# A change to a kernel

A Trainium2 kernel in raw Bass. Each change is traced through the code before it is run; then its result is given, and at the end why.

## The inputs

From the reference program:

~~~python
kernel_name = 'mk_flamingo_gated_d1_seqx_r8_7c5b67'
~~~

The reference program's inputs, by name, type and shape:

~~~text
x: float32 [4, 256, 256]
ctx_1024: float32 [4, 256, 128]
g_xattn: float32 [1]
g_ffn: float32 [1]
L0_xattn_Wq: float32 [128, 128]
L0_xattn_bq: float32 [128]
L0_xattn_Wk: float32 [128, 128]
L0_xattn_bk: float32 [128]
L0_ffn_w_gating: float32 [2, 256, 1024]
L0_ffn_w_linear: float32 [1024, 256]
~~~

## The kernel

This version passes the check below.

~~~python
from contextlib import ExitStack
import concourse.bass as bass
from concourse import mybir
F32 = mybir.dt.float32
F16 = mybir.dt.float16
BF16 = mybir.dt.bfloat16
FP8 = mybir.dt.float8e4
U16 = mybir.dt.uint16
I32 = mybir.dt.int32
ALU = mybir.AluOpType
ACT = mybir.ActivationFunctionType
AX_X = mybir.AxisListType.X
P = 128
ACT_SCALE = 2.0 ** -8
ROUND_TO_E4M3 = 1.5 * 2.0 ** 30
WL_SLOPE = 2.0 ** 20 - 4
WL_OFFSET = 2.0 ** 14
def flamingo_block(nc, params_ctxT, x, xT, w_gating, w_linear, out):
    B, _, LT, D = x.shape
    KC, L = xT.shape[2], xT.shape[3]
    C = params_ctxT.shape[0]
    NPAR = 2 * C + 4
    NWG, _, _, _, WCOLS = w_gating.shape
    HT = w_linear.shape[1]
    assert L == LT * P and D == KC * P and C == P and 2 * L == 512
    JC = WCOLS // P
    GB = 2
    G = B // GB
    TOK = GB * L
    TT = TOK // P
    NAP = 3
    NAQ = 5
    LAG = 3
    EPS = 1e-5
    WLC = 1
    WARM_UP = 6
    CTX_CUTS = ((0, 1), (1, 2), (2, 4))
    SPLIT = 4
    STEPS = [divmod(n, HT) + (0, GB) for n in range(G * HT - SPLIT)]
    STEPS += [(G - 1, j, i, i + 1) for i in range(GB) for j in range(HT - SPLIT, HT)]
    S = len(STEPS)
    X_AFTER = (3, 6)
    ctx = ExitStack()
    with ctx:
        def sb(name, shape, dt):
            return ctx.enter_context(nc.sbuf_tensor(name, shape, dt))
        def sem(name):
            return ctx.enter_context(nc.semaphore(name))
        par = sb("par", [P, NPAR + B * L], F32)
        wqT, wkT = par[:, 0:P], par[:, P:2 * P]
        bq, bk = par[:, 2 * P:2 * P + 1], par[:, 2 * P + 1:2 * P + 2]
        gates = par[:, 2 * P + 2:2 * P + 4]
        cT = par[:, NPAR:]
        x_sb = sb("x_sb", [P, B, LT, D], F32)
        xT_sb = sb("xT_sb", [P, B, KC, L], F32)
        wg8 = sb("wg8", [P, NWG, KC, 2, WCOLS], FP8)
        wl32 = sb("wl32", [P, HT, D], F32)
        wl_exp = sb("wl_exp", [P, HT, D], F32)
        wl_big = sb("wl_big", [P, HT, D], F32)
        wl_sum = sb("wl_sum", [P, HT, D], F32)
        wl_q = sb("wl_q", [P, HT, D], BF16)
        idle = sb("idle", [P, TOK], BF16)
        table = sb("table", [P, 1], F32)
        ident = sb("ident", [P, P], F32)
        neg_half = sb("neg_half", [P, B, LT], F32)
        tg = sb("tg", [P, 2], F32)
        ntg = sb("ntg", [P, 1], F32)
        yscale = sb("yscale", [P, 1], F32)
        qT = sb("qT", [P, B * L], F32)
        kT = sb("kT", [P, B * L], F32)
        nmax = sb("nmax", [P, B, LT], F32)
        esum = sb("esum", [P, B, LT], F32)
        rsum = sb("rsum", [P, B, LT], F32)
        e = sb("e", [P, B, LT, L], F32)
        attn = sb("attn", [P, B, LT, L], F32)
        attnT = sb("attnT", [P, B, KC, D], F32)
        st1 = sb("st1", [P, B, LT, 6], F32)
        mv1 = sb("mv1", [P, B, LT, 2], F32)
        ve1 = sb("ve1", [P, B, LT], F32)
        r1 = sb("r1", [P, B, LT], F32)
        s1 = sb("s1", [P, B, LT], F32)
        nr1 = sb("nr1", [P, B, LT], F32)
        nms1 = sb("nms1", [P, B, LT], F32)
        xs = sb("xs", [P, B, LT, D], F32)
        x2 = sb("x2", [P, B, LT, D], F32)
        st2 = sb("st2", [P, B, LT, 6], F32)
        mv2 = sb("mv2", [P, B, LT, 2], F32)
        ve2 = sb("ve2", [P, B, LT], F32)
        r2 = sb("r2", [P, B, LT], F32)
        nm2 = sb("nm2", [P, B, LT], F32)
        nmr2 = sb("nmr2", [P, B, LT], F32)
        xh = sb("xh", [P, B, LT, D], F32)
        xq = sb("xq", [P, B // GB, KC, TOK], FP8)
        gl = sb("gl", [P, 2, TOK], BF16)
        ap = sb("ap", [P, NAP, TOK], F16)
        aq = sb("aq", [P, NAQ, TOK], F16)
        ys = sb("ys", [P, B, LT, D], F32)
        yo = sb("yo", [P, B, LT, D], F32)
        bank = [ctx.enter_context(nc.psum_tensor(f"bank{i}", [P, 512], F32)) for i in range(8)]
        def halves(t):
            return t[:, :].rearrange("p (a c) -> p a c", a=2)
        q_b = [bank[0], bank[1]]
        k_b = [bank[7], bank[5]]
        enrg = bank[2:6]
        turn_b = [bank[6], bank[1]]
        pv_b = [bank[7], bank[0]]
        gate_b = bank[2:4]
        up_b = bank[4:6]
        y_b = [bank[0:2], bank[6:8]]
        x2_b = [bank[6], bank[1], bank[6], bank[7]]
        s_ctx = [sem(f"s_ctx{c}") for c in range(len(CTX_CUTS))]
        s_x = [sem(f"s_x{b}") for b in range(B)]
        s_xT = [sem(f"s_xT{b}") for b in range(B)]
        s_wg = [sem(f"s_wg{c}") for c in range(NWG)]
        s_wl = [sem(f"s_wl{h}") for h in range(2)]
        ident_zero = sem("ident_zero")
        ident_ready = sem("ident_ready")
        consts_ready = sem("consts_ready")
        gates_ready = sem("gates_ready")
        yscale_ready = sem("yscale_ready")
        idle_ready = sem("idle_ready")
        ntg_ready = sem("ntg_ready")
        q_done = sem("q_done")
        k_done = sem("k_done")
        q_ready = sem("q_ready")
        k_ready = sem("k_ready")
        energy_done = sem("energy_done")
        max_ready = sem("max_ready")
        exp_ready = sem("exp_ready")
        rsum_ready = sem("rsum_ready")
        attn_ready = sem("attn_ready")
        pool_attn_ready = sem("pool_attn_ready")
        attn_turned = sem("attn_turned")
        attnT_ready = sem("attnT_ready")
        pv_done = sem("pv_done")
        st1_ready = sem("st1_ready")
        mv1_ready = sem("mv1_ready")
        ve1_ready = sem("ve1_ready")
        r1_ready = sem("r1_ready")
        nr1_ready = sem("nr1_ready")
        s1_ready = sem("s1_ready")
        nms1_ready = sem("nms1_ready")
        xs_ready = sem("xs_ready")
        act_xs_ready = sem("act_xs_ready")
        x2_ready = sem("x2_ready")
        st2_ready = sem("st2_ready")
        mv2_ready = sem("mv2_ready")
        ve2_ready = sem("ve2_ready")
        wl_exp_ready = sem("wl_exp_ready")
        wl_big_ready = sem("wl_big_ready")
        wl_sum_ready = sem("wl_sum_ready")
        wl_q_ready = sem("wl_q_ready")
        r2_ready = sem("r2_ready")
        nm2_ready = sem("nm2_ready")
        nmr2_ready = sem("nmr2_ready")
        xh_ready = sem("xh_ready")
        act_xh_ready = sem("act_xh_ready")
        xh_turned = sem("xh_turned")
        xq_ready = sem("xq_ready")
        gate_done = sem("gate_done")
        up_done = sem("up_done")
        gelu_ready = sem("gelu_ready")
        prod_ready = sem("prod_ready")
        aq_ready = sem("aq_ready")
        ffn2_done = sem("ffn2_done")
        scaled_ready = sem("scaled_ready")
        pool_y_ready = sem("pool_y_ready")
        y_ready = sem("y_ready")
        s_out = sem("s_out")
        def last_step(b):
            return max(s for s, (g, _, i0, i1) in enumerate(STEPS) if GB * g + i0 <= b < GB * g + i1)
        block = ctx.enter_context(nc.Block())
        @block.sync
        def _(sp):
            for c, (b0, b1) in enumerate(CTX_CUTS):
                cols = slice(NPAR + b0 * L if b0 else 0, NPAR + b1 * L)
                sp.dma_start(par[:, cols], params_ctxT[:, cols]).then_inc(s_ctx[c], 16)
            for b in range(B):
                sp.dma_start(x_sb[:, b], x[b]).then_inc(s_x[b], 16)
            def load_w_linear(h):
                half = slice(h * HT // 2, (h + 1) * HT // 2)
                sp.dma_start(wl32[:, half], w_linear[:, half]).then_inc(s_wl[h], 16)
            load_w_linear(0)
            for b in range(B):
                sp.dma_start(xT_sb[:, b], xT[b]).then_inc(s_xT[b], 16)
            load_w_linear(1)
            for k in range(GB * LT):
                b, t = divmod(k, LT)
                sp.wait_ge(pool_y_ready, k + 1)
                sp.dma_start(out[b, :, t], yo[:, b, t]).then_inc(s_out, 16)
            sp.wait_ge(pool_y_ready, GB * LT + 1)
            sp.dma_start(out[2, :, 1], yo[:, 2, 1]).then_inc(s_out, 16)
            sp.wait_ge(y_ready, 1)
            sp.dma_start(out[2, :, 0], yo[:, 2, 0]).then_inc(s_out, 16)
            for t in range(LT):
                sp.wait_ge(y_ready, t + 2)
                sp.dma_start(out[3, :, t], yo[:, 3, t]).then_inc(s_out, 16)
            sp.wait_ge(s_out, 16 * B * LT)
        @block.gpsimd
        def _(pool):
            nc.gpsimd.memset(neg_half[:, :, :], -0.5).then_inc(consts_ready, 1)
            nc.gpsimd.memset(ident[:, :], 0.0).then_inc(ident_zero, 1)
            pool.wait_ge(ident_zero, 1)
            nc.gpsimd.affine_select(out=ident[:, :], in_=ident[:, :], compare_op=ALU.not_equal, fill=1.0,
                                    base=0, pattern=[[-1, P]], channel_multiplier=1).then_inc(ident_ready, 1)
            def load_w_gating(c):
                pool.dma_start(wg8[:, c], w_gating[c]).then_inc(s_wg[c], 16)
            def shift_x(b):
                pool.wait_ge(nms1_ready, 1)
                for t in range(LT):
                    nc.gpsimd.tensor_scalar(xs[:, b, t], x_sb[:, b, t], 1.0, nms1[:, b, t:t + 1], ALU.mult,
                                            ALU.add).then_inc(xs_ready, 1)
            def scales1():
                pool.wait_ge(mv1_ready, LT * B)
                nc.gpsimd.tensor_scalar(ve1[:, :, :], mv1[:, :, :, 1], EPS, None, ALU.add).then_inc(ve1_ready, 1)
                pool.wait_ge(ve1_ready, 1)
                nc.gpsimd.tensor_tensor(r1[:, :, :], ve1[:, :, :], neg_half[:, :, :], ALU.pow).then_inc(r1_ready, 1)
                pool.wait_ge(r1_ready, 1)
                pool.wait_ge(ntg_ready, 1)
                nc.gpsimd.tensor_scalar(nr1[:, :, :], r1[:, :, :], ntg[:, 0:1], None, ALU.mult).then_inc(nr1_ready, 1)
                nc.gpsimd.tensor_scalar(s1[:, :, :], r1[:, :, :], tg[:, 0:1], None, ALU.mult).then_inc(s1_ready, 1)
                pool.wait_ge(nr1_ready, 1)
                nc.gpsimd.tensor_tensor(nms1[:, :, :], nr1[:, :, :], mv1[:, :, :, 0], ALU.mult).then_inc(nms1_ready, 1)
            def rstd2(b):
                pool.wait_ge(ve2_ready, b + 1)
                nc.gpsimd.tensor_tensor(r2[:, b], ve2[:, b], neg_half[:, 0], ALU.pow).then_inc(r2_ready, 1)
                if b >= 2:
                    pool.wait_ge(r2_ready, b + 1)
                    pool.wait_ge(nm2_ready, b - 1)
                    nc.gpsimd.tensor_tensor(nmr2[:, b], nm2[:, b], r2[:, b], ALU.mult).then_inc(nmr2_ready, 1)
            def normalise(b):
                pool.wait_ge(rsum_ready, b + 1)
                for t in range(LT):
                    nc.gpsimd.tensor_scalar(attn[:, b, t], e[:, b, t], rsum[:, b, t:t + 1], 1.0, ALU.mult,
                                            ALU.mult).then_inc(pool_attn_ready, 1)
            def add_residual(k):
                b, t = divmod(k, LT)
                pool.wait_ge(scaled_ready, b + 1)
                nc.gpsimd.tensor_tensor(yo[:, b, t], ys[:, b, t], x2[:, b, t], ALU.add).then_inc(pool_y_ready, 1)
            def wl_tile(t, c):
                return t[:, c * WLC:(c + 1) * WLC].rearrange("p j d -> p (j d)")
            def wl_constant(c):
                pool.wait_ge(wl_exp_ready, 2 * c * WLC // HT + 1)
                nc.gpsimd.tensor_scalar(wl_tile(wl_big, c), wl_tile(wl_exp, c), WL_SLOPE, WL_OFFSET, ALU.mult,
                                        ALU.add).then_inc(wl_big_ready, 1)
            def wl_up(c):
                pool.wait_ge(wl_big_ready, c + 1)
                nc.gpsimd.tensor_tensor(wl_tile(wl_sum, c), wl_tile(wl_big, c), wl_tile(wl32, c),
                                        ALU.add).then_inc(wl_sum_ready, 1)
            def wl_down(c):
                pool.wait_ge(wl_sum_ready, c + 1)
                nc.gpsimd.tensor_tensor(wl_tile(wl_q, c), wl_tile(wl_sum, c), wl_tile(wl_big, c),
                                        ALU.subtract).then_inc(wl_q_ready, 1)
            def round_wl(c):
                wl_constant(c)
                wl_up(c)
                wl_down(c)
            pool.wait_ge(s_ctx[1], 16)
            for c in range(NWG):
                load_w_gating(c)
            pool.wait_ge(consts_ready, 1)
            scales1()
            shift_x(0)
            shift_x(1)
            wl_constant(0)
            normalise(B - 1)
            wl_up(0)
            rstd2(0)
            wl_down(0)
            wl_constant(1)
            rstd2(1)
            wl_up(1)
            wl_down(1)
            round_wl(2)
            rstd2(2)
            round_wl(3)
            round_wl(4)
            rstd2(3)
            for c in range(5, HT // WLC):
                round_wl(c)
            for k in range(LT * GB):
                add_residual(k)
            pool.wait_ge(scaled_ready, GB + 1)
            nc.gpsimd.tensor_tensor(yo[:, 2, 1], ys[:, 2, 1], x2[:, 2, 1], ALU.add).then_inc(pool_y_ready, 1)
        @block.scalar
        def _(act):
            act.wait_ge(s_ctx[0], 16)
            nc.scalar.activation(tg[:, :], gates, ACT.Tanh).then_inc(gates_ready, 1)
            def q_out(b):
                act.wait_ge(q_done, b + 1)
                nc.scalar.activation(qT[:, b * L:(b + 1) * L], q_b[b % 2][:, 0:L], ACT.Identity,
                                     bias=bq).then_inc(q_ready, 1)
            def k_out(b):
                act.wait_ge(k_done, b + 1)
                nc.scalar.activation(kT[:, b * L:(b + 1) * L], k_b[b % 2][:, 0:L], ACT.Identity,
                                     bias=bk).then_inc(k_ready, 1)
            def exps(b):
                act.wait_ge(max_ready, b + 1)
                for t in range(LT):
                    nc.scalar.activation(e[:, b, t], halves(enrg[b])[:, t], ACT.Exp,
                                         bias=nmax[:, b, t:t + 1],
                                         accum_out=esum[:, b, t:t + 1]).then_inc(exp_ready, 1)
            def attn_out(b):
                act.wait_ge(attn_turned, b + 1)
                nc.scalar.copy(attnT[:, b].rearrange("p k d -> p (k d)"), turn_b[b % 2][:, :]).then_inc(attnT_ready, 1)
            def shift_x(b):
                act.wait_ge(nms1_ready, 1)
                for t in range(LT):
                    nc.scalar.activation(xs[:, b, t], x_sb[:, b, t], ACT.Identity,
                                         bias=nms1[:, b, t:t + 1]).then_inc(act_xs_ready, 1)
            def norm2(b):
                act.wait_ge(nmr2_ready, b - 1)
                for t in range(LT):
                    nc.scalar.activation(xh[:, b, t], x2[:, b, t], ACT.Identity, bias=nmr2[:, b, t:t + 1],
                                         scale=r2[:, b, t:t + 1]).then_inc(act_xh_ready, 1)
            def xq_out(b):
                act.wait_ge(xh_turned, b + 1)
                g, o = b // GB, (b % GB) * L
                nc.scalar.activation(xq[:, g, :, o:o + L], halves(x2_b[b]), ACT.Copy,
                                     saturate=False).then_inc(xq_ready, 1)
            def gelu(s):
                _, _, i0, i1 = STEPS[s]
                toks = slice(i0 * L, i1 * L)
                act.wait_ge(gate_done, s + 1)
                if s >= 2:
                    act.wait_ge(prod_ready, s - 1)
                nc.scalar.activation(gl[:, s % 2, toks], gate_b[s % 2][:, toks],
                                     ACT.Gelu_apprx_tanh).then_inc(gelu_ready, 1)
            def scale_out(b):
                g, i = divmod(b, GB)
                act.wait_ge(ffn2_done, last_step(b) + 1)
                if b == 0:
                    act.wait_ge(yscale_ready, 1)
                nc.scalar.activation(ys[:, b].rearrange("p t d -> p (t d)"), y_b[g][i][:, :], ACT.Copy,
                                     scale=yscale[:, 0:1]).then_inc(scaled_ready, 1)
            q_out(0)
            k_out(0)
            q_out(1)
            k_out(1)
            q_out(2)
            k_out(2)
            exps(0)
            q_out(3)
            k_out(3)
            exps(1)
            attn_out(0)
            exps(2)
            exps(3)
            attn_out(1)
            attn_out(2)
            nc.scalar.activation(table[:, :], tg[:, 0:1], ACT.Gelu_apprx_tanh)
            shift_x(2)
            attn_out(3)
            shift_x(3)
            xq_out(0)
            xq_out(1)
            for s in range(S):
                if s == S - 1:
                    act.wait_ge(ffn2_done, last_step(2) + 1)
                    nc.scalar.activation(ys[:, 2, 1], halves(y_b[1][0])[:, 1], ACT.Copy,
                                         scale=yscale[:, 0:1]).then_inc(scaled_ready, 1)
                gelu(s)
                if s == X_AFTER[0] - 2:
                    norm2(2)
                if s == X_AFTER[1] - 2:
                    norm2(3)
                if s == X_AFTER[0]:
                    xq_out(2)
                if s == X_AFTER[1]:
                    xq_out(3)
                if s == HT + LAG:
                    scale_out(0)
                if s == HT + LAG + 1:
                    scale_out(1)
        @block.vector
        def _(dve):
            def stats1(b):
                dve.wait_ge(s_x[b], 16)
                for t in range(LT):
                    nc.vector.bn_stats(st1[:, b, t], x_sb[:, b, t]).then_inc(st1_ready, 1)
                for t in range(LT):
                    dve.wait_ge(st1_ready, LT * b + t + 1)
                    nc.vector.bn_aggr(mv1[:, b, t], st1[:, b, t]).then_inc(mv1_ready, 1)
            def row_max(b):
                dve.wait_ge(energy_done, b + 1)
                nc.vector.tensor_reduce(nmax[:, b], halves(enrg[b]), AX_X, ALU.max,
                                        negate=True).then_inc(max_ready, 1)
            def invert_sum(b):
                dve.wait_ge(exp_ready, LT * (b + 1))
                nc.vector.reciprocal(rsum[:, b], esum[:, b]).then_inc(rsum_ready, 1)
            def normalise(b):
                invert_sum(b)
                dve.wait_ge(rsum_ready, b + 1)
                for t in range(LT):
                    nc.vector.tensor_scalar(attn[:, b, t], e[:, b, t], rsum[:, b, t:t + 1], None,
                                            ALU.mult).then_inc(attn_ready, 1)
            def add_attention(b):
                dve.wait_ge(pv_done, b + 1)
                dve.wait_ge(s1_ready, 1)
                if b < 2:
                    dve.wait_ge(xs_ready, LT * (b + 1))
                else:
                    dve.wait_ge(act_xs_ready, LT * (b - 1))
                for t in range(LT):
                    nc.vector.scalar_tensor_tensor(x2[:, b, t], halves(pv_b[b % 2])[:, t], s1[:, b, t:t + 1], xs[:, b, t],
                                                   ALU.mult, ALU.add).then_inc(x2_ready, 1)
            def stats2(b, t):
                dve.wait_ge(x2_ready, LT * b + t + 1)
                nc.vector.bn_stats(st2[:, b, t], x2[:, b, t]).then_inc(st2_ready, 1)
            def moments2(b):
                for t in range(LT):
                    dve.wait_ge(st2_ready, LT * b + t + 1)
                    nc.vector.bn_aggr(mv2[:, b, t], st2[:, b, t]).then_inc(mv2_ready, 1)
                dve.wait_ge(mv2_ready, LT * (b + 1))
                nc.vector.tensor_scalar(ve2[:, b], mv2[:, b, :, 1], EPS, None, ALU.add).then_inc(ve2_ready, 1)
                if b >= 2:
                    nc.vector.tensor_scalar(nm2[:, b], mv2[:, b, :, 0], -1.0, None, ALU.mult).then_inc(nm2_ready, 1)
            def norm2(b):
                dve.wait_ge(r2_ready, b + 1)
                for t in range(LT):
                    nc.vector.tensor_scalar(xh[:, b, t], x2[:, b, t], mv2[:, b, t, 0:1], r2[:, b, t:t + 1],
                                            ALU.subtract, ALU.mult).then_inc(xh_ready, 1)
            def wl_exponents(h):
                dve.wait_ge(s_wl[h], 16)
                half = slice(h * HT // 2, (h + 1) * HT // 2)
                nc.vector.tensor_scalar(wl_exp[:, half].bitcast(I32), wl32[:, half].bitcast(I32), 0x7F800000, None,
                                        ALU.bitwise_and).then_inc(wl_exp_ready, 1)
            def product(s):
                _, _, i0, i1 = STEPS[s]
                toks = slice(i0 * L, i1 * L)
                dve.wait_ge(up_done, s + 1)
                dve.wait_ge(gelu_ready, s + 1)
                if s >= NAP:
                    dve.wait_ge(aq_ready, s - NAP + 1)
                nc.vector.scalar_tensor_tensor(ap[:, s % NAP, toks], up_b[s % 2][:, toks], ACT_SCALE,
                                               gl[:, s % 2, toks], ALU.mult, ALU.mult).then_inc(prod_ready, 1)
            def round_product(s):
                _, _, i0, i1 = STEPS[s]
                toks = slice(i0 * L, i1 * L)
                dve.wait_ge(prod_ready, s + 1)
                if s >= NAQ:
                    dve.wait_ge(ffn2_done, s - NAQ + 1)
                nc.vector.tensor_scalar(aq[:, s % NAQ, toks].bitcast(U16), ap[:, s % NAP, toks].bitcast(U16),
                                        ROUND_TO_E4M3, ROUND_TO_E4M3, ALU.add, ALU.subtract).then_inc(aq_ready, 1)
            def finish(b, t):
                g, i = divmod(b, GB)
                dve.wait_ge(ffn2_done, last_step(b) + 1)
                nc.vector.scalar_tensor_tensor(yo[:, b, t], halves(y_b[g][i])[:, t], yscale[:, 0:1],
                                               x2[:, b, t], ALU.mult, ALU.add).then_inc(y_ready, 1)
            nc.vector.memset(idle[:, :], 0.0).then_inc(idle_ready, 1)
            dve.wait_ge(gates_ready, 1)
            nc.vector.tensor_scalar(ntg[:, :], tg[:, 0:1], -1.0, None, ALU.mult).then_inc(ntg_ready, 1)
            nc.vector.tensor_scalar(yscale[:, :], tg[:, 1:2], 1.0 / ACT_SCALE, None, ALU.mult).then_inc(yscale_ready, 1)
            for b in range(B - 1):
                stats1(b)
            row_max(0)
            stats1(B - 1)
            row_max(1)
            normalise(0)
            wl_exponents(0)
            row_max(2)
            normalise(1)
            row_max(3)
            normalise(2)
            wl_exponents(1)
            invert_sum(B - 1)
            for b in range(2):
                add_attention(b)
                stats2(b, 0)
                stats2(b, 1)
                moments2(b)
            norm2(0)
            norm2(1)
            add_attention(2)
            stats2(2, 0)
            stats2(2, 1)
            moments2(2)
            add_attention(3)
            dve.wait_ge(yscale_ready, 1)
            for s in range(S):
                product(s)
                if s >= 1:
                    round_product(s - 1)
                if s == 1:
                    stats2(B - 1, 0)
                    stats2(B - 1, 1)
                if s == 2:
                    moments2(B - 1)
            round_product(S - 1)
            dve.wait_ge(scaled_ready, GB + 1)
            finish(2, 0)
            finish(3, 0)
            finish(3, 1)
        @block.tensor
        def _(pe):
            pe.wait_ge(idle_ready, 1)
            for i in range(WARM_UP):
                nc.tensor.matmul(turn_b[0][:, :], idle[:, 0:P], idle[:, :], start=True, stop=True)
            def project_q(b):
                pe.wait_ge(s_ctx[min(b, len(CTX_CUTS) - 1)], 16)
                if b >= 2:
                    pe.wait_ge(q_ready, b - 1)
                nc.tensor.matmul(q_b[b % 2][:, 0:L], wqT, cT[:, b * L:(b + 1) * L], start=True,
                                 stop=True).then_inc(q_done, 1)
            def project_k(b):
                if b >= 2:
                    pe.wait_ge(k_ready, b - 1)
                nc.tensor.matmul(k_b[b % 2][:, 0:L], wkT, cT[:, b * L:(b + 1) * L], start=True,
                                 stop=True).then_inc(k_done, 1)
            def energy(b):
                pe.wait_ge(q_ready, b + 1)
                pe.wait_ge(k_ready, b + 1)
                for t in range(LT):
                    m = b * L + t * P
                    mm = nc.tensor.matmul(halves(enrg[b])[:, t], qT[:, m:m + P], kT[:, b * L:(b + 1) * L],
                                          start=True, stop=True)
                mm.then_inc(energy_done, 1)
            def turn(to, src):
                for k in range(KC):
                    for t in range(LT):
                        mm = nc.tensor.transpose(halves(to)[:, k, t * P:(t + 1) * P],
                                                 src[:, t, k * P:(k + 1) * P], ident[:, :])
                return mm
            def turn_attention(b):
                if b == 0:
                    pe.wait_ge(ident_ready, 1)
                if b < B - 1:
                    pe.wait_ge(attn_ready, LT * (b + 1))
                else:
                    pe.wait_ge(pool_attn_ready, LT)
                if b >= 2:
                    pe.wait_ge(attnT_ready, b - 1)
                if b == 1:
                    pe.wait_ge(q_ready, B)
                turn(turn_b[b % 2], attn[:, b]).then_inc(attn_turned, 1)
            def attend(b, tiles=range(LT)):
                pe.wait_ge(attnT_ready, b + 1)
                pe.wait_ge(s_xT[b], 16)
                if b < 2:
                    pe.wait_ge(q_ready if b else k_ready, 3)
                if b >= 2:
                    pe.wait_ge(x2_ready, LT * (b - 1))
                for t in tiles:
                    for k in range(KC):
                        mm = nc.tensor.matmul(halves(pv_b[b % 2])[:, t], xT_sb[:, b, k, t * P:(t + 1) * P],
                                              attnT[:, b, k], start=(k == 0), stop=(k == KC - 1))
                if t == LT - 1:
                    mm.then_inc(pv_done, 1)
            def turn_x2(b):
                if b < 2:
                    pe.wait_ge(xh_ready, LT * (b + 1))
                else:
                    pe.wait_ge(act_xh_ready, LT * (b - 1))
                if b < 2:
                    pe.wait_ge(attnT_ready, B - 1 + b)
                elif b == 2:
                    pe.wait_ge(xq_ready, 1)
                else:
                    pe.wait_ge(x2_ready, LT * 3)
                turn(x2_b[b], xh[:, b]).then_inc(xh_turned, 1)
            def ffn1(s):
                g, j, i0, i1 = STEPS[s]
                toks = slice(i0 * L, i1 * L)
                if j == 0:
                    pe.wait_ge(xq_ready, GB * (g + 1))
                if s == 0:
                    pe.wait_ge(exp_ready, LT * B)
                if g == 0 and j % JC == 0:
                    pe.wait_ge(s_wg[j // JC], 16)
                c, o = j // JC, (j % JC) * P
                if s >= 2:
                    pe.wait_ge(gelu_ready, s - 1)
                for k in range(KC):
                    mm = nc.tensor.matmul(gate_b[s % 2][:, toks], wg8[:, c, k, 0, o:o + P], xq[:, g, k, toks],
                                          start=(k == 0), stop=(k == KC - 1))
                mm.then_inc(gate_done, 1)
                if s >= 2:
                    pe.wait_ge(prod_ready, s - 1)
                for k in range(KC):
                    mm = nc.tensor.matmul(up_b[s % 2][:, toks], wg8[:, c, k, 1, o:o + P], xq[:, g, k, toks],
                                          start=(k == 0), stop=(k == KC - 1))
                mm.then_inc(up_done, 1)
            def ffn2(s):
                g, j, i0, i1 = STEPS[s]
                pe.wait_ge(aq_ready, s + 1)
                if g == 0 and j % WLC == 0:
                    pe.wait_ge(wl_q_ready, j // WLC + 1)
                if s == 0:
                    pe.wait_ge(x2_ready, LT * B)
                    pe.wait_ge(xq_ready, 2)
                if s == HT:
                    pe.wait_ge(xq_ready, B)
                for i, t in ((i, t) for i in range(i0, i1) for t in range(LT)):
                    m = (i * LT + t) * P
                    mm = nc.tensor.matmul(halves(y_b[g][i])[:, t], aq[:, s % NAQ, m:m + P], wl_q[:, j],
                                          start=(j == 0 and t == 0), stop=(j == HT - 1), skip_group_check=True)
                mm.then_inc(ffn2_done, 1)
            project_q(0)
            project_k(0)
            project_q(1)
            project_k(1)
            energy(0)
            project_q(2)
            project_k(2)
            energy(1)
            project_q(3)
            project_k(3)
            energy(2)
            turn_attention(0)
            energy(3)
            attend(0, [0])
            turn_attention(1)
            attend(0, [1])
            turn_attention(2)
            attend(1)
            turn_attention(3)
            attend(2)
            attend(3, [0])
            turn_x2(0)
            turn_x2(1)
            attend(3, [1])
            for s in range(S):
                ffn1(s)
                if s >= LAG:
                    ffn2(s - LAG)
                if s == X_AFTER[0]:
                    turn_x2(2)
                if s == X_AFTER[1]:
                    turn_x2(3)
            for s in range(S - LAG, S):
                ffn2(s)
def kernel(x, ctx_1024, g_xattn, g_ffn, L0_xattn_Wq, L0_xattn_bq, L0_xattn_Wk, L0_xattn_bk,
           L0_ffn_w_gating, L0_ffn_w_linear):
    import numpy as np
    import concourse.bacc as bacc
    from concourse.bass_utils import run_bass_kernel_spmd
    x, ctx_1024, g_xattn, g_ffn, wq, bq, wk, bk, wg, wl = (
        np.asarray(a) for a in (x, ctx_1024, g_xattn, g_ffn, L0_xattn_Wq, L0_xattn_bq, L0_xattn_Wk, L0_xattn_bk,
                                L0_ffn_w_gating, L0_ffn_w_linear))
    B, L, D = x.shape
    C = ctx_1024.shape[2]
    H = wg.shape[2]
    NWG = 4
    cols = [wq.T, wk.T, bq[:, None], bk[:, None], np.broadcast_to(g_xattn[None, :], (P, 1)),
            np.broadcast_to(g_ffn[None, :], (P, 1))]
    arrays = {
        "params_ctxT": np.concatenate(cols + [ctx_1024.transpose(2, 0, 1).reshape(C, B * L)], axis=1),
        "x": x.reshape(B, L // P, P, D).transpose(0, 2, 1, 3),
        "xT": x.transpose(0, 2, 1).reshape(B, D // P, P, L).transpose(0, 2, 1, 3),
        "w_gating": wg.reshape(2, D // P, P, NWG, H // NWG).transpose(3, 2, 1, 0, 4),
        "w_linear": wl.reshape(H // P, P, D).transpose(1, 0, 2),
    }
    arrays = {k: np.ascontiguousarray(v) for k, v in arrays.items()}
    nc = bacc.Bacc("TRN2", target_bir_lowering=False, num_devices=1)
    args = [nc.dram_tensor(k, v.shape, mybir.dt.from_np(v.dtype), kind="ExternalInput").ap()
            for k, v in arrays.items()]
    out = nc.dram_tensor("out", (B, P, L // P, D), F32, kind="ExternalOutput").ap()
    flamingo_block(nc, *args, out)
    r = run_bass_kernel_spmd(nc, [arrays], core_ids=[0])
    y = r.results[0]["out"]
    return y.transpose(0, 2, 1, 3).reshape(B, L, D)
~~~

## The check

Each version is built for the chip and then run in the instruction-level simulator with its race detector on. The run must end, and the outputs must be finite and agree with the reference within bounds. A version can fail by a data race, a semaphore race, a deadlock, NaN or inf, wrong values, a read of memory that it has not written, or a refusal by the build. The simulator fills memory that was never written with NaN and refuses most reads of bytes that still belong to an earlier tile.

## Change 1, to the kernel above

~~~diff
--- before.py
+++ after.py
@@ -39,7 +39,7 @@
     STEPS = [divmod(n, HT) + (0, GB) for n in range(G * HT - SPLIT)]
     STEPS += [(G - 1, j, i, i + 1) for i in range(GB) for j in range(HT - SPLIT, HT)]
     S = len(STEPS)
-    X_AFTER = (3, 6)
+    X_AFTER = (3, 5)
     ctx = ExitStack()
     with ctx:
         def sb(name, shape, dt):
@@ -189,13 +189,12 @@
                 sp.wait_ge(pool_y_ready, k + 1)
                 sp.dma_start(out[b, :, t], yo[:, b, t]).then_inc(s_out, 16)
             sp.wait_ge(pool_y_ready, GB * LT + 1)
-            sp.dma_start(out[2, :, 1], yo[:, 2, 1]).then_inc(s_out, 16)
             sp.wait_ge(y_ready, 1)
-            sp.dma_start(out[2, :, 0], yo[:, 2, 0]).then_inc(s_out, 16)
+            sp.dma_start(out[2], yo[:, 2]).then_inc(s_out, 16)
             for t in range(LT):
                 sp.wait_ge(y_ready, t + 2)
                 sp.dma_start(out[3, :, t], yo[:, 3, t]).then_inc(s_out, 16)
-            sp.wait_ge(s_out, 16 * B * LT)
+            sp.wait_ge(s_out, 16 * (GB * LT + 1 + LT))
         @block.gpsimd
         def _(pool):
             nc.gpsimd.memset(neg_half[:, :, :], -0.5).then_inc(consts_ready, 1)
@@ -274,8 +273,10 @@
             round_wl(2)
             rstd2(2)
             round_wl(3)
-            round_wl(4)
+            wl_constant(4)
+            wl_up(4)
             rstd2(3)
+            wl_down(4)
             for c in range(5, HT // WLC):
                 round_wl(c)
             for k in range(LT * GB):
@@ -355,10 +356,6 @@
             xq_out(0)
             xq_out(1)
             for s in range(S):
-                if s == S - 1:
-                    act.wait_ge(ffn2_done, last_step(2) + 1)
-                    nc.scalar.activation(ys[:, 2, 1], halves(y_b[1][0])[:, 1], ACT.Copy,
-                                         scale=yscale[:, 0:1]).then_inc(scaled_ready, 1)
                 gelu(s)
                 if s == X_AFTER[0] - 2:
                     norm2(2)
@@ -372,6 +369,9 @@
                     scale_out(0)
                 if s == HT + LAG + 1:
                     scale_out(1)
+                act.wait_ge(ffn2_done, last_step(2) + 1)
+                nc.scalar.activation(ys[:, 2, 1], halves(y_b[1][0])[:, 1], ACT.Copy,
+                                     scale=yscale[:, 0:1]).then_inc(scaled_ready, 1)
         @block.vector
         def _(dve):
             def stats1(b):
@@ -478,8 +478,10 @@
             add_attention(3)
             dve.wait_ge(yscale_ready, 1)
             for s in range(S):
+                if s == S - 1:
+                    round_product(s - 1)
                 product(s)
-                if s >= 1:
+                if 1 <= s < S - 1:
                     round_product(s - 1)
                 if s == 1:
                     stats2(B - 1, 0)
~~~

### Trace

1. The hunks, in order.
 - `X_AFTER = (3, 5)`: moves `norm2(3)` on ACT from s=4 to s=3, and `xq_out(3)` (ACT) and `turn_x2(3)` (PE, bank 7) from s=6 to s=5.
 - SP: the two stores of `yo[:, 2, 1]` and `yo[:, 2, 0]` become one `out[2] <- yo[:, 2]`. The final wait becomes `16 * (GB * LT + 1 + LT)`.
 - Pool: `round_wl(4)` is opened up, with `rstd2(3)` between `wl_up(4)` and `wl_down(4)`. It touches `wl_big`, `wl_sum`, `wl_q`, `r2`, `nmr2`.
 - ACT, first place: the block under `if s == S - 1:` before `gelu(s)` is removed (a wait on `ffn2_done`, a write of `ys[:, 2, 1]` from bank 6, an increment of `scaled_ready`).
 - ACT, second place: the same three lines come back after `scale_out(1)`, without the `if`.
 - DVE: at s = S-1, `round_product(s - 1)` goes before `product(s)`.

2. `X_AFTER`. Does `norm2(3)` at ACT s=3 have its inputs? It waits `nmr2_ready >= 2`, met by Pool's `rstd2(3)`, which needs `ve2_ready >= 4` from DVE `moments2(3)`, called at DVE s=2 after `product(2)`. `product(2)` needs `gelu_ready >= 3`, and `gelu(2)` precedes `norm2(3)` on ACT. There is no cycle here. `turn_x2(3)` at PE s=5 waits `act_xh_ready >= 4` and `x2_ready >= 6`. The latter orders it after the reads of `pv_b[0]` (bank 7) for b=2. `xq_out(3)` waits `xh_turned >= 4`. Group 1's first `ffn2`, at s = HT, waits `xq_ready >= B` before it overwrites bank 7. This hunk closes.

3. SP. The merged store reads both halves of `yo[:, 2]`. `yo[:, 2, 1]` comes from Pool, covered by `pool_y_ready >= 5`; `yo[:, 2, 0]` comes from `finish(2, 0)`, covered by `y_ready >= 1`. Both waits stand above the store. Shapes agree: `out[2]` is [P, LT, D] and so is `yo[:, 2]`. The stores number 4 + 1 + 2 = 7, so 112, and the wait is 16*(4+1+2) = 112. It closes.

4. Pool. `wl_down(4)` now waits behind `rstd2(3)`, hence behind DVE s=2. Its result is needed by `ffn2(4)`, which PE issues at s=7. DVE s=2 needs `up_done >= 3` and `gelu_ready >= 3`, neither of which depends on `wl_q` chunk 4. `wl_down(4)` still waits `wl_sum_ready >= 5`. Closed with no cycle.

5. DVE. At s = S-1, `round_product(S-2)` waits `prod_ready >= S-1`, given by `product(S-2)` in the trip before. The middle trips still round s-1 after `product(s)`; `round_product(S-1)` follows the loop. Each step is rounded exactly once, in order, so the meaning of `aq_ready` holds. If NAQ holds it back, `ffn2_done >= S-2-NAQ+1` counts steps whose `aq` came earlier. Closed.

6. ACT, the moved lines. At which level do they stand? In the removed text, `if s == S - 1:` is at 16 columns and its body at 20. The added
 `act.wait_ge(ffn2_done, last_step(2) + 1)`
 is at 16 columns, level with `gelu(s)` and `if s == HT + LAG + 1:`. The `for s in range(S):` is at 12. So the lines are part of the loop body, under no condition, and are emitted in every trip, s = 0 included.

7. What does the wait ask? `STEPS` has 2*HT - 4 paired steps (indices 0 to 2*HT-5), then four steps of (1, j, 0, 1) at indices 2*HT-4 to 2*HT-1, then four of (1, j, 1, 2), so S = 2*HT + 4. For b=2 the last step with g=1 and i0=0 is 2*HT-1. The wait is therefore `ffn2_done >= 2*HT`. Since HT is at least SPLIT = 4, that is at least 8.

8. First trip, s=0, on ACT: `gelu(0)` waits `gate_done >= 1`, which PE's `ffn1(0)` gives; it issues and brings `gelu_ready` to 1. None of the `if` bodies applies at s=0: X_AFTER[0]-2 = 1, X_AFTER[1]-2 = 3, the others are later. ACT then stands at `ffn2_done >= 2*HT`.

9. Can PE raise `ffn2_done` that far while ACT stands there? PE issues `ffn1(0)` and `ffn1(1)`. `ffn1(2)` waits `gelu_ready >= 1`, met, and for the up half `prod_ready >= 1`, met by DVE's `product(0)`. `ffn1(3)` waits `gelu_ready >= s - 1 = 2`. Only `gelu(1)` supplies it, and that is in ACT's trip s=1, behind the blocked wait. PE's `ffn2(0)` comes after `ffn1(3)` in program order, so it is never reached.

10. DVE: `product(0)` completes, then `product(1)` waits `gelu_ready >= 2` and stops. Pool reaches `rstd2(2)`, whose inputs came before the loop, then stops at `rstd2(3)`, waiting for `ve2_ready >= 4`. SP waits for `pool_y_ready >= 1`. `ffn2_done` remains 0.

11. Does another instruction increment `ffn2_done`? The only increment is `mm.then_inc(ffn2_done, 1)` in `ffn2`. The Trainium skill describes engines as separate instruction streams that meet only through semaphores, and the ScalarE queue as strict FIFO, so `gelu(1)` cannot pass the blocked activation. The cycle is complete: ACT needs `ffn2`, PE's `ffn2(0)` is behind `ffn1(3)`, and `ffn1(3)` needs `gelu(1)` on ACT.

12. Could something else fail first? Extra increments of `scaled_ready` and early reads of bank 6 would follow from repeating the block, but all of them lie behind the wait that never passes. Before it, the instruction order on every engine matches the passing code, apart from Pool's reordering, closed in step 4. The repeated activation has legal operands: PSUM read, SBUF fp32 write.

13. Weighing: the SP, Pool, DVE and `X_AFTER` edits hold. The unconditional wait in the ACT loop stops ACT in trip 0 on every schedule, with PE at `ffn1(3)`, DVE at `product(1)` and Pool at `rstd2(3)`. The forecast is a deadlock.

Verdict before the run: it deadlocks (chance of passing: 2 in 100).

### Result

The version deadlocked.

~~~text
DeadlockException: Deadlock detected!
simulate(): machine quiescent with 23 timeline(s) still parked — deadlock:
  core 0 I-152: parked on SemWait { wait: SyncWait { sync_type: semaphore, id: 149, ant_name: Some("ve2_ready"), wait_mode: sem_ge_imm, wait_value: Some(4), wait_reg: None }, receive_overhead_ns: 35 }
  core 0 I-240: parked on SemWait { wait: SyncWait { sync_type: semaphore, id: 166, ant_name: Some("ffn2_done"), wait_mode: sem_ge_imm, wait_value: Some(16), wait_reg: None }, receive_overhead_ns: 8 }
  core 0 I-476: parked on SemWait { wait: SyncWait { sync_type: semaphore, id: 163, ant_name: Some("gelu_ready"), wait_mode: sem_ge_imm, wait_value: Some(2), wait_reg: None }, receive_overhead_ns: 7 }
[cut]
~~~

## Trying a fix

Steps 6 to 11 found it. `ffn2_done` 16 is ACT's unconditional `last_step(2) + 1`, which is 15 + 1. `ve2_ready` 4 is Pool's `rstd2(3)`. `gelu_ready` 2 fits both `ffn1(3)` and `product(1)`. The block needs `if s == S - 1:` in its new place after `gelu(s)`.

~~~diff
--- before.py
+++ after.py
@@ -370,7 +370,8 @@
                 if s == HT + LAG + 1:
                     scale_out(1)
-                act.wait_ge(ffn2_done, last_step(2) + 1)
-                nc.scalar.activation(ys[:, 2, 1], halves(y_b[1][0])[:, 1], ACT.Copy,
-                                     scale=yscale[:, 0:1]).then_inc(scaled_ready, 1)
+                if s == S - 1:
+                    act.wait_ge(ffn2_done, last_step(2) + 1)
+                    nc.scalar.activation(ys[:, 2, 1], halves(y_b[1][0])[:, 1], ACT.Copy,
+                                         scale=yscale[:, 0:1]).then_inc(scaled_ready, 1)
         @block.vector
         def _(dve):
~~~

The block is emitted once, after `gelu(S - 1)`, so ACT supplies every `gelu` before waiting for `ffn2_done` 16, which no longer depends on a later ACT instruction. `scaled_ready` again ends at 3, matching the waits for `GB + 1` on Pool and DVE. Bank 6 is complete by then, and DVE reads it only after the increment. The remaining risk is a fault in the other hunks that the deadlock hid; their waits and the store total of 112 recount correctly. Chance of passing: 95 in 100.

The patched version passed the check.

The run confirms that the condition ends the deadlock and that no other fault stood behind it in the simulator; the patched version was not run on a chip. The patch cures the fault and gives up no part of the change: the block still comes after the last `gelu`. The same lines directly below the loop would issue in the same order. No run tested the other hunks alone.

## Why change 1 failed

A wait that stands in a loop body under no condition is issued in every trip, and in each the count it asks for must be reachable without anything its own engine issues later. The rule follows from the code's in-order ACT stream. Before the change, `if s == S - 1:` kept the block out of all earlier trips.

A chip would hang too (not run): the code makes the waits circular, and the Trainium skill's page "Debugging Trainium Hangs" lists unsatisfiable semaphore waits as a cause.

The trace in hindsight. Step 6 decided it, reading the indent of the added wait; steps 7 to 11 followed it to the cycle, and they hold. Step 12's aside about early reads of bank 6 is wrong: each repeated read stands behind its own wait for every `ffn2` step of b=2, so none could come early. The patched version passed with the other edits in place, so the check accepts the merged store, the `X_AFTER` change and the Pool and DVE reorderings closed in steps 2 to 5, taken together.

To carry over. When a change moves a wait near a loop's end, read its indent against the loop header, then ask whether the count it awaits can be reached while that engine is still in the first trip that issues it, here trip 0.
